# A change to a kernel

A Trainium2 kernel in raw Bass. Each change is traced through the code before it is run; then its result is given, and at the end why.

## The inputs

The reference program's inputs, by name, type and shape:

~~~text
x: float32 [1, 2048, 256]
ctx_1024: float32 [1, 1601, 256]
mask_Bx1xS2_bf1: bool [1, 1, 1601]
L0_attn_Wq: float32 [256, 256]
L0_attn_bq: float32 [256]
L0_attn_Wk: float32 [256, 256]
L0_attn_bk: float32 [256]
L0_attn_Wv: float32 [256, 256]
L0_attn_bv: float32 [256]
L0_attn_Wo: float32 [256, 256]
L0_attn_bo: float32 [256]
L0_attn_gamma: float32 [256]
L0_attn_beta: float32 [256]
L0_attn_W1: float32 [256, 1024]
L0_attn_b1: float32 [1024]
L0_attn_W2: float32 [1024, 256]
L0_attn_b2: float32 [256]
L0_xattn_Wq: float32 [256, 256]
L0_xattn_bq: float32 [256]
L0_xattn_Wk: float32 [256, 256]
L0_xattn_bk: float32 [256]
L0_xattn_Wv: float32 [256, 256]
L0_xattn_bv: float32 [256]
L0_xattn_Wo: float32 [256, 256]
L0_xattn_bo: float32 [256]
L0_ffn_wi: float32 [1024, 256]
L0_ffn_bi: float32 [1024]
L0_ffn_wo: float32 [256, 1024]
L0_ffn_bo: float32 [256]
L0_ffn_lora_A: float32 [8, 16, 256]
L0_ffn_lora_B: float32 [8, 1024, 16]
L0_ffn_gate_w: float32 [8, 256]
L0_ffn_gate_b: float32 [8]
L1_attn_qkv_w: float32 [768, 256]
L1_attn_qkv_b: float32 [768]
L1_attn_fc_w: float32 [256, 256]
L1_attn_fc_b: float32 [256]
L1_xattn_Wq: float32 [256, 256]
L1_xattn_bq: float32 [256]
L1_xattn_Wk: float32 [256, 256]
L1_xattn_bk: float32 [256]
L1_xattn_Wv: float32 [256, 256]
L1_xattn_bv: float32 [256]
L1_xattn_Wo: float32 [256, 256]
L1_xattn_bo: float32 [256]
L1_ffn_gate_w: float32 [256, 8]
L1_ffn_gate_b: float32 [8]
L1_ffn_w1: float32 [8, 256, 1024]
L1_ffn_b1: float32 [8, 1024]
L1_ffn_w2: float32 [8, 1024, 256]
L1_ffn_b2: float32 [8, 256]
~~~

## The kernel

This version passes the check below. Parts that the changes do not touch are left out, as marked.

~~~python
import concourse.bass as bass
from concourse import mybir
from contextlib import ExitStack
from functools import partial
F32 = mybir.dt.float32
BF16 = mybir.dt.bfloat16
U8 = mybir.dt.uint8
U32 = mybir.dt.uint32
I32 = mybir.dt.int32
ALU = mybir.AluOpType
ACT = mybir.ActivationFunctionType
AX = mybir.AxisListType
P = 128
S = 2048
D = 256
DT = D // P
# ... lines 17 to 20 left out
SH = 16
COLUMNS = 32
NSH = D // SH
GH = 4
NG = NSH // GH
QC = 512
NQ = S // QC
QT = QC // P
DFF = 1024
FT = DFF // P
E = 8
# ... lines 32 to 39 left out
BAND = 64
BAND_PARTS = ((0, P, 0), (P, 3 * P, 0), (3 * P, QC, P))
class Attention:
    def __init__(self, kind, keys, head_dim):
        self.kind, self.keys, self.head_dim = kind, keys, head_dim
        self.tiles = keys // P + (1 if kind == "band" else 0)
        self.halves = head_dim // SH
        self.heads = GH // self.halves
        self.units = self.heads // 2
        self.pairs = [len(self.key_tiles(c)) for c in range(NQ)]
        self.pairs_group = sum(self.pairs)
        self.jobs = [self.heads * QT * len(self.max_chunks(QT * c)) for c in range(NQ)]
        self.jobs_group = sum(self.jobs)
    def key_tiles(self, c):
        if self.kind == "band":
            return list(range(QT // 2))
        if self.kind == "causal":
            return list(range(min(self.tiles, QT * (c + 1))))
        return list(range(self.tiles))
    def first_query(self, c, kt):
        return max(kt - QT * c, 0) * P if self.kind == "causal" else 0
    def key_start(self, i):
        if self.kind == "band":
            return min(max(i * P - BAND, 0), self.keys - P)
        return i * P
    def max_chunks(self, t):
        if self.kind == "band":
            lo, hi = max(t * P - BAND, 0), min((t + 1) * P + BAND, S)
            return [(lo, hi - lo)]
        end = min(self.keys, (t + 1) * P) if self.kind == "causal" else self.keys
        return [(k, min(QC, end - k)) for k in range(0, end, QC)]
# ... lines 71 to 134 left out
def prepare(nc, t, c, x_tok, x_fm, masks, q_st, k_st, v_grp, load_weights):
    with ExitStack() as ctx:
        user = ctx.enter_context(nc.sbuf_tensor("user_mask", [1, CTX], U8))
        rows = ctx.enter_context(nc.sbuf_tensor("mask_rows", [1, 3, S], BF16))
        ones = ctx.enter_context(nc.sbuf_tensor("ones_bf", [P, P], BF16))
        done, s_x, s_user, s_rows, s_store, s_ones, s_ones_set, s_zeros = (
            ctx.enter_context(nc.semaphore(n)) for n in ("const_done", "load_x", "load_mask", "mask_rows",
# ... lines 142 to 205 left out
class RowNorm:
    def __init__(self, nc, name, sb, pb, sem, x_tok, x_fm, cst, gain=None):
# ... lines 208 to 212 left out
        self.ps = [pb(f"rn_ps{i}", [P, QC], F32) for i in range(2)] if x_fm is not None else None
# ... lines 214 to 220 left out
    def root(self, act, quad):
        q = slice(quad * 4, quad * 4 + 4)
# ... lines 223 to 225 left out
    def scale(self, dve, quad):
        q = slice(quad * 4, quad * 4 + 4)
# ... lines 228 to 252 left out
def load_stacks(sp, at, g, slot, q_st, k_st, parts_q, parts_k, s_load):
    for n, (qp, kp) in enumerate(zip(Q_PARTS, K_PARTS)):
        rows = slice(n, ROWS_SPLIT, len(Q_PARTS))
        for st, parts, part, length in ((q_st, parts_q, qp, S), (k_st, parts_k, kp, at.keys)):
            src = parts[part, bass.ds(g * GH * SH, GH * SH), 0:length]
# ... lines 258 to 260 left out
class GroupAhead:
    def __init__(self, nc, at, name, maxima, stacks, parts, s_load, mask, cst):
        self.at, self.maxima, self.stacks, self.parts, self.s_load, self.mask = at, maxima, stacks, parts, s_load, mask
# ... lines 264 to 276 left out
    def load(self, sp, part):
        if part == 0:
# ... lines 279 to 290 left out
class StepAhead:
# ... lines 292 to 302 left out
    def load(self, sp, part):
        self.maxima.load(sp, part)
# ... lines 305 to 312 left out
def project(nc, at, name, x_fm, kv_fm, kv_source, weights, value_rows, parts_q, parts_k, ahead, cst,
            clear_values=None):
    units = [(side, m, k, min(QC, n - k)) for m in range(DT) for side, n in ((0, S), (1, at.keys))
             for k in range(0, n, QC)]
    first = len(units) // DT
# ... lines 318 to 324 left out
    with ExitStack() as ctx:
        def sb(n, shape, dt):
            return ctx.enter_context(nc.sbuf_tensor(f"{name}_{n}", shape, dt))
# ... lines 328 to 335 left out
        ps_m = [ctx.enter_context(nc.psum_tensor(f"{name}_psm{i}", [P, QC], F32)) for i in range(2)]
        ps_v = ps_m + [ctx.enter_context(nc.psum_tensor(f"{name}_psv{i}", [P, QC], F32)) for i in range(2)]
# ... lines 338 to 344 left out
        def _(sp):
# ... lines 346 to 348 left out
            for u, (side, m, k, n) in enumerate(units):
# ... lines 350 to 355 left out
                dst = (parts_q, parts_k)[side]
# ... lines 357 to 364 left out
            for x in ahead.turn_at:
                if x >= entries_after(len(units) - 1).stop:
                    ahead.send(sp, x, s_read)
            for i in range(NS):
                sp.wait_ge(s_store[i], 16 * len(range(i, len(units), NS)))
            ahead.finish(sp)
        @block.tensor
        def _(pe):
            def entries(some):
                for x in some:
# ... lines 375 to 378 left out
                    ahead.product(pe, x, ps_m[x % 2], s_product)
# ... lines 380 to 389 left out
            for u, (side, m, k, n) in enumerate(units):
# ... lines 391 to 398 left out
                src = (x_fm, kv_fm)[side]
                if u >= NB:
                    pe.wait_ge(s_high, u - NB + 1)
                for t in range(DT):
                    mm = pe.matmul(ps[u % NB][:, 0:n], w_sb[:, side, t, m * P:(m + 1) * P], src[:, t, k:k + n],
# ... lines 404 to 406 left out
            entries(range(entries_after(len(units) - 1).stop, ahead.count))
        @block.scalar
        def _(act):
            act.wait_ge(weights.s_q, 32 * weights.loads)
            for u, (side, m, k, n) in enumerate(units):
# ... lines 412 to 414 left out
                act.activation(exact[:, u % 2, 0:n], ps[u % NB][:, 0:n], ACT.Identity,
                               bias=bias_sb[:, side, m:m + 1]).then_inc(s_exact, 1)
                if u >= NS:
                    act.wait_ge(s_store[u % NS], 16 * (u // NS))
                act.activation(parts[:, u % NS, 0, 0:n], ps[u % NB][:, 0:n], ACT.Identity,
                               bias=bias_sb[:, side, m:m + 1]).then_inc(s_high, 1)
        @block.gpsimd
        def _(pool):
# ... lines 423 to 427 left out
            for u, (side, m, k, n) in enumerate(units):
# ... lines 429 to 433 left out
        def _(dve):
            def low(u):
                n = units[u][3]
# ... lines 437 to 441 left out
            def entries(some):
                for x in some:
                    dve.wait_ge(s_product, x + 1)
                    ahead.reduce(dve, x, ps_m[x % 2], s_read, x + 1)
# ... lines 446 to 452 left out
            for u, (side, m, k, n) in enumerate(units):
# ... lines 454 to 466 left out
            low(len(units) - 1)
            entries(range(entries_after(len(units) - 1).stop, ahead.count))
class MaxStream:
    AHEAD = {"full": 84, "causal": 64, "band": 14}
    @staticmethod
    def sequence(at, groups):
        out, waiting = [], []
        for dg in range(groups):
            for c in range(NQ):
                jobs = [(h, a, i, k, n) for h in range(at.heads) for a in range(QT)
# ... lines 477 to 485 left out
    def windows(cls, at):
        one, two = cls.sequence(at, 1), cls.sequence(at, 2)
        ahead = cls.AHEAD[at.kind]
# ... lines 489 to 492 left out
    def spread(self, at):
        starts = {(0, c): sum(at.pairs[:c]) for c in range(NQ)}
        starts[(1, 0)] = at.pairs_group
        due = [(max(starts[step] - 1.5, 1), x + 1) for step, x in self.turn_at.items() if step in starts]
        due.append((at.pairs_group, len(self.entries)))
        knots = [(0, 0)]
        while knots[-1][0] < at.pairs_group:
# ... lines 500 to 506 left out
        self.places, done = [], 0
        for k in range(at.pairs_group):
# ... lines 509 to 513 left out
            self.places.append(row)
class BankRing:
    def __init__(self, at, body, end, turn_at, banks):
        self.banks = banks
        self.order = []
        for g in range(NG):
            stream, k = body if g < NG - 1 else end, 0
            for c in range(NQ):
                for i in range(at.pairs[c]):
                    self.order += [("max", g, x) for place in stream.places[k] for x in place]
                    if i == turn_at and g * NQ + c > 0:
                        self.order.append(("out", g * NQ + c - 1))
                    k += 1
        self.order.append(("out", NG * NQ - 1))
        self.index = {step: r for r, step in enumerate(self.order)}
    def bank(self, step):
        return self.banks[self.index[step] % len(self.banks)]
    def before(self, step):
        r = self.index[step] - len(self.banks)
        return self.order[r] if r >= 0 else None
    def same(self, groups):
        firsts = {self.index[("max", g, 0)] % len(self.banks) for g in groups}
        return len(firsts) == 1
class Maxima:
    def __init__(self, nc, at, name, sb, stacks, cst):
        self.at, self.cst = at, cst
        self.q_st, self.k_st = stacks
        self.columns = at.heads * QT
        self.part = sb(f"{name}_part_max", [P, self.columns, 4], F32)
# ... lines 543 to 549 left out
    def sent(self, engine, n):
        if type(n) is int and n < self.early:
            engine.wait_ge(self.s_early, 16 * self.at.heads * (n + 1))
        else:
            engine.wait_ge(self.s_sent, 16 * self.at.heads * (n + 1 - self.early))
    def product(self, pe, g, entry, bank, s_product):
        at, q_st, k_st, cst = self.at, self.q_st, self.k_st, self.cst
# ... lines 557 to 565 left out
        masked = at.kind == "band" or (at.kind == "causal" and k + w == (t + 1) * P)
        for half in range(at.halves):
            rows = ROW_MASK + 1 if half == 0 else ROWS_SPLIT
            j = at.halves * h + half
            for q in range(0, P, COLUMNS):
                start = t * P + q
                mm = pe.matmul(out[q:q + COLUMNS, :], q_st[0:rows, slot, j, start:start + COLUMNS],
                               k_st[0:rows, slot, j, k:k + w], start=(half == 0),
                               stop=(half == at.halves - 1 and not masked), skip_group_check=True)
        if masked:
            if at.kind == "band":
                m, edge = cst["band_q"][:, k - t * P + BAND:k - t * P + BAND + w], out
            else:
                m, edge = cst["causal_q"][:, :], bank[:, w - P:w]
            for q in range(0, P, COLUMNS):
                mm = pe.matmul(edge[q:q + COLUMNS, :], cst["ident_bf"][:, q:q + COLUMNS], m, start=False, stop=True,
                               skip_group_check=True)
        mm.then_inc(s_product, 1)
    def reduce(self, dve, g, entry, bank, s_read, count):
        dg, c = entry[1:3]
        n = (g + dg) * NQ + c
        if entry[0] == "turn":
            if not (type(n) is int and n == 0):
                self.sent(dve, n - 1)
            dve.tensor_copy(self.row[:, :], bank[:, :].bitcast(BF16)[0:self.columns, 0:P]).then_inc(s_read, 1)
            return
        h, a, i, k, w, last = entry[3:]
        dve.tensor_reduce(self.part[:, h * QT + a, i:i + 1], bank[:, 0:w], AX.X, ALU.max).then_inc(s_read, 1)
        if last:
            dve.wait_ge(s_read, count)
            dve.tensor_reduce(self.neg[:, :], self.part[:, :, 0:len(self.at.max_chunks(QT * c))], AX.X, ALU.max,
                              negate=True).then_inc(self.s_found, 1)
            dve.wait_ge(self.s_found, n + 1)
    def send(self, queue, s_sent, slot, c, s_read, count):
        queue.wait_ge(s_read, count)
        for h in range(self.at.heads):
            queue.dma_start(self.q_st[ROW_MAX:ROW_MAX + 1, bass.ds(slot, 1), self.at.halves * h,
                                   c * QC:(c + 1) * QC],
# ... lines 604 to 610 stand in the diff
    V_FIRST = 6 if at.kind == "band" else 2
    TURN_AT = 1 if at.kind == "band" else 2
    body.spread(at)
    end.spread(at)
    with ExitStack() as ctx:
        def sb(n, shape, dt):
            return ctx.enter_context(nc.sbuf_tensor(f"{name}_{n}", shape, dt))
        def pb(n, shape, dt):
            return ctx.enter_context(nc.psum_tensor(f"{name}_{n}", shape, dt))
        def sem(n):
            cst["semaphores"].append(nc.alloc_semaphore(f"{name}_{n}"))
            return cst["semaphores"][-1]
# ... lines 623 to 630 stand in the diff
        s_pv = sem("pv")
        s_vgrp = sem("vgrp")
        s_msc = sem("msc")
        s_mred = sem("mred")
        s_ocopy = sem("ocopy")
        s_turn = sem("turn")
        s_inv = sem("inv")
        s_norm = sem("norm")
        block = ctx.enter_context(nc.Block())
        def pairs_before(g, c):
            return g * at.pairs_group + sum(at.pairs[:c])
        def entries_before(g):
# ... lines 643 to 648 stand in the diff
            with sp.Fori(0, NG - 1) as g:
                sp.wait_ge(s_load, 16 * LOADS * (g + 1))
                sp.wait_ge(s_pv, 2 + pairs_before(g, 0))
                load_stacks(sp, at, g + 1, slot(g + 1), q_st, k_st, parts_q, parts_k, s_load)
            sp.wait_ge(s_pv, 2 + pairs_before(NG, 0))
# ... lines 654 to 660 stand in the diff
            def group(g, stream):
                pool.wait_ge(s_pv, 2 + pairs_before(g, 0))
                for some in (slice(0, V_FIRST), slice(V_FIRST, at.tiles)):
                    pool.tensor_copy(v_grp[:, some, :, 0:SH],
                                     v_tok[:, some, bass.ds(g * GH * SH, GH * SH)]
                                     .rearrange("p t (j d) -> p t j d", d=SH)).then_inc(s_vgrp, 1)
                for (dg, c), x in stream.turn_at.items():
                    maxima.send(pool, maxima.s_sent, slot(g + dg), c, s_mred, entries_before(g) + x + 1)
            for g in range(NG):
                group(g, body if g < NG - 1 else end)
# ... lines 671 to 680 stand in the diff
                        for q in range(0, P, COLUMNS):
                            pe.matmul(bank[q:q + COLUMNS, hh, :], cst["ident_bf"][:, q:q + COLUMNS],
                                      cst["band_k"][:, edge, :], start=True, stop=True, skip_group_check=True)
                        for n, (lo, hi, q0) in enumerate(BAND_PARTS):
                            key, qs = at.key_start(t + n), t * P + q0
                            for half in range(HALVES):
                                rows = ROW_MAX + 1 if half == 0 else ROWS_SPLIT
                                j = HALVES * h + half
                                for q in range(0, P, COLUMNS):
                                    mm = pe.matmul(bank[q:q + COLUMNS, hh, lo:hi],
                                                   k_st[0:rows, bass.ds(slot(g), 1), j, key + q:key + q + COLUMNS],
                                                   q_st[0:rows, bass.ds(slot(g), 1), j, qs:qs + hi - lo],
                                                   start=False, stop=True, skip_group_check=True)
                    else:
                        q0 = at.first_query(c, kt)
                        for q in range(0, P, COLUMNS):
                            key = kt * P + q
                            mm = pe.matmul(bank[q:q + COLUMNS, hh, q0:QC],
                                           k_st[0:ROW_MAX + 1, bass.ds(slot(g), 1), h, key:key + COLUMNS],
                                           q_st[0:ROW_MAX + 1, bass.ds(slot(g), 1), h, c * QC + q0:(c + 1) * QC],
                                           start=True, stop=True, skip_group_check=True)
                        if at.kind == "causal" and kt >= QT * c:
# ... lines 703 to 711 stand in the diff
                    if c == 0:
# ... lines 713 to 719 stand in the diff
                    for part, (lo, hi, q0) in enumerate(BAND_PARTS):
# ... lines 721 to 733 stand in the diff
                user = ring.before(step)
                if user is None:
                    return
                if user[0] == "out":
                    pe.wait_ge(s_norm, user[1] + 1)
                else:
                    pe.wait_ge(s_mred, entries_before(user[1]) + user[2] + 1)
            def turn_out(n):
                step = ("out", n)
                pe.wait_ge(s_ocopy, n + 2)
                bank_free(step)
                for a in range(QT):
                    mm = pe.transpose(ring.bank(step)[:, a * P:(a + 1) * P], o_raw[:, a * P:(a + 1) * P],
                                      cst["ident"][:, :])
                mm.then_inc(s_turn, 1)
            def group(g, stream, before):
                k = 0
                for c in range(NQ):
                    n = g * NQ + c
# ... lines 753 to 760 stand in the diff
                        if before is not None:
                            times_v(*before)
                        places[3]()
                        if i == TURN_AT and n > 0:
                            turn_out(n - 1)
                        before = (g, c, i, k, kt)
                        k += 1
                return before
            def entries(g, stream, place):
                for x in place:
                    stream_entry(g, stream, x)
            def stream_entry(g, stream, x):
                ahead = [i for i, e in enumerate(stream.entries) if e[1] == 1]
                if ahead and x == ahead[0]:
                    pe.wait_ge(s_load, 16 * LOADS * (g + 2))
                step = ("max", g, x)
                bank_free(step)
                maxima.product(pe, g, stream.entries[x], ring.bank(step), s_msc)
            before = None
            for g in range(NG):
                before = group(g, body if g < NG - 1 else end, before)
            times_v(*before)
            turn_out(NG * NQ - 1)
        @block.scalar
        def _(act):
            def copy_o(g, c):
                n = g * NQ + c
                act.wait_ge(s_pv, 2 + pairs_before(g, c + 1))
                act.wait_ge(s_turn, n + 1)
                act.activation(o_raw[:, :], ps_o[:, :], ACT.Copy).then_inc(s_ocopy, 1)
            def group(g, first=False):
                k = 0
# ... lines 793 to 815 stand in the diff
            def normalise(g, c, like):
                gg, cc = (g - 1, NQ - 1) if c < 0 else (g, c)
                n = g * NQ + c
                bank = ring.bank(("out", like * NQ + c))
                heads = bank[:, :].rearrange("p (a j d) -> p a j d", a=QT, j=GH)
                dve.wait_ge(s_turn, n + 2)
                if like * NQ + c > 0:
                    dve.wait_ge(s_norm, n)
                dve.reciprocal(inv_den[:, :, :, :], heads[:, :, :, SH:SH + 1]).then_inc(s_inv, 1)
                dve.wait_ge(s_inv, n + 1)
                dve.tensor_tensor(o_tok[:, cc * QT:(cc + 1) * QT, bass.ds(gg * GH * SH, GH * SH)]
                                  .rearrange("p a (j d) -> p a j d", d=SH), heads[:, :, :, 0:SH],
                                  inv_den[:, :, :, :].to_broadcast((P, QT, GH, SH)), ALU.mult).then_inc(s_norm, 1)
            def group(g, stream, like):
                k = 0
                for c in range(NQ):
                    for i in range(at.pairs[c]):
                        for place in stream.places[k]:
                            for x in place:
                                count = entries_before(g) + x + 1
                                dve.wait_ge(s_msc, count)
                                maxima.reduce(dve, g, stream.entries[x], ring.bank(("max", like, x)), s_mred, count)
                        if i == TURN_AT and not (like == 0 and c == 0):
                            normalise(g, c - 1, like)
                        k += 1
            group(0, body, 0)
            if ring.same(range(1, NG - 1)):
                with dve.Fori(1, NG - 1) as g:
                    group(g, body, 1)
            else:
                for g in range(1, NG - 1):
                    group(g, body, g)
            group(NG - 1, end, NG - 1)
            normalise(NG, -1, NG)
# ... lines 850 to 855 left out
def close_attention(nc, name, x_tok, dst, x_fm, o_tok, closing, keep, cst):
    with ExitStack() as ctx:
        def sb(n, shape, dt):
            return ctx.enter_context(nc.sbuf_tensor(f"{name}_{n}", shape, dt))
        def pb(n, shape, dt):
            return ctx.enter_context(nc.psum_tensor(f"{name}_{n}", shape, dt))
# ... lines 862 to 866 left out
        ps_o = [pb(f"pso{i}", [P, QC], F32) for i in range(2)]
        ps_y = [pb(f"psy{i}", [P, QC], F32) for i in range(2)]
        s_turn, s_fm, s_mm, s_base, s_y = map(sem, ("turn", "fm", "mm", "base", "y"))
        norm = RowNorm(nc, name, sb, pb, sem, dst, x_fm, cst, gain)
# ... lines 871 to 943 left out
        self.at, self.name, self.keep, self.mask = at, name, keep, mask
        self.parts_q, self.parts_k, self.values = parts_q, parts_k, values
class Plan:
    LEAD = 5
    TURN_AT = 2
    def __init__(self, segments):
        self.segments = segments
        self.steps = [(si, c, g) for si in range(len(segments)) for c in range(NQ) for g in range(NG)]
        self.pairs, self.first = [], []
        for s, (si, c, g) in enumerate(self.steps):
            self.first.append(len(self.pairs))
            self.pairs += [(s, i, kt) for i, kt in enumerate(segments[si].at.key_tiles(c))]
# ... lines 956 to 958 left out
        self.out_at = [self.first[s + 1] + (self.TURN_AT if s + 1 < len(self.steps) else 1)
# ... lines 960 to 964 left out
    def place_entries(self):
        placed, waiting = [], []
        for s, (si, c, g) in enumerate(self.steps):
# ... lines 968 to 970 left out
            start, end = (self.first[s - 1] - self.LEAD, self.first[s] - self.LEAD) if s else (-1, -1)
            weight, all_weight = 0, sum(j[4] + 60 for j in jobs)
            for x, job in enumerate(jobs):
                position = start + (end - start) * weight / all_weight
# ... lines 975 to 983 left out
        self.places = [[[] for _ in range(4)] for _ in range(self.total)]
        for x, (position, _) in enumerate(placed):
            if position >= 0:
                self.places[int(position)][int(4 * (position % 1))].append(x)
# ... lines 988 to 997 left out
    def close_chunks(self, project_next):
        for k, (si, c) in enumerate(self.chunks):
            start = self.out_at[NG * k + NG - 1]
# ... lines 1001 to 1013 left out
    def unit(self, pair, side, m, k, n):
        u = len(self.unit_list)
        self.unit_list.append((side, m, k, n))
        self.tasks[pair].append(("unit", u))
        self.tasks[pair + 1].append(("low", u))
    def project_keys(self, at):
        units = [(m, k, min(QC, at.keys - k)) for m in range(DT) for k in range(0, at.keys, QC)]
        for u, (m, k, n) in enumerate(units):
# ... lines 1022 to 1025 left out
    def set_ring(self, banks):
        self.banks, self.order = banks, []
        for p in range(self.total + 32):
            if p < self.total:
                self.order += [("max", x) for place in self.places[p] for x in place]
# ... lines 1031 to 1038 left out
class StepMaxima:
    def __init__(self, nc, plan, name, sb, q_st, k_st, masks, cst):
# ... lines 1041 to 1043 left out
        self.part = sb(f"{name}_part_max", [P, GH * QT, 4], F32)
# ... lines 1045 to 1055 left out
    def load(self, sp, s):
        si, c, g = self.plan.steps[s]
        seg = self.plan.segments[si]
        heads = slice(g * GH * SH, (g + 1) * GH * SH)
# ... lines 1060 to 1064 left out
        for n, (qp, kp) in enumerate(zip(Q_PARTS, K_PARTS)):
            rows = slice(n, ROWS_SPLIT, len(Q_PARTS))
            sp.dma_start(self.keys[s % 3][rows, :, 0:keys],
                         seg.parts_k[kp, heads, 0:keys].rearrange("(j d) n -> d j n", d=SH))\
                .then_inc(self.s_load[s % 3], 16)
            sp.dma_start(self.queries[rows, start:start + GH * QC].rearrange("p (j n) -> p j n", j=GH),
                         seg.parts_q[qp, heads, c * QC:(c + 1) * QC].rearrange("(j d) n -> d j n", d=SH))\
# ... lines 1072 to 1088 left out
    def reduce(self, dve, x, bank, s_read, count):
# ... lines 1090 to 1096 left out
        dve.tensor_reduce(self.part[:, h * QT + a, i:i + 1], bank[:, 0:w], AX.X, ALU.max).then_inc(s_read, 1)
        if last:
            dve.wait_ge(s_read, count)
            dve.tensor_reduce(self.neg[:, :], self.part[:, :, 0:i + 1], AX.X, ALU.max,
# ... lines 1101 to 1114 left out
def decoder_attention(nc, name, plan, maxima, q_st, x_tok, x_fm, ctx_fm, t, cst):
# ... lines 1116 to 1119 left out
    with ExitStack() as ctx:
        def sb(n, shape, dt):
            return ctx.enter_context(nc.sbuf_tensor(f"{name}_{n}", shape, dt))
# ... lines 1123 to 1127 left out
        prob = sb("prob", [P, 2, GH, QC], F32)
# ... lines 1129 to 1143 left out
        ps_s = [ctx.enter_context(nc.psum_tensor(f"{name}_ps_s{i}", [P, QC], F32)) for i in range(3)]
        plan.set_ring([ctx.enter_context(nc.psum_tensor(f"{name}_ps_m{i}", [P, QC], F32)) for i in range(4)])
        ps_o = ctx.enter_context(nc.psum_tensor(f"{name}_ps_o", [P, QC], F32))
        s_scores, s_prob, s_pv, s_msc, s_mred, s_ocopy, s_turn, s_inv_den, s_norm = map(
            sem, ("scores", "prob", "pv", "msc", "mred", "ocopy", "turn", "inv_den", "norm"))
# ... lines 1149 to 1159 left out
        def _(sp):
            def stored(u):
                sp.wait_ge(s_store[u % 2], 16 * (u // 2 + 1))
            def load(s):
                si, c, g = plan.steps[s]
                sp.wait_ge(s_scores, GH * plan.first[s - 2])
                if si == 1:
                    for u, (side, m, k, n) in enumerate(plan.unit_list):
                        if m == g * GH * SH // P and (side == "k" or k == c * QC):
                            stored(u)
                maxima.load(sp, s)
            def store(u):
                side, m, k, n = plan.unit_list[u]
# ... lines 1173 to 1175 left out
                dst = segments[1].parts_q if side == "q" else segments[1].parts_k
# ... lines 1177 to 1202 left out
        def _(pe):
            def bank_free(step):
# ... lines 1205 to 1207 left out
                kind = user[0]
                if kind == "max":
                    pe.wait_ge(s_mred, user[1] - plan.ahead + 1)
                elif kind == "out":
                    pe.wait_ge(s_norm, user[1] + 1)
                elif kind == "turn":
                    pe.wait_ge(s_ofm, user[1] * QT + user[2] + 1)
                elif kind == "prod":
                    pe.wait_ge(s_y, user[1] * QT + user[2] + 1)
                elif kind == "fm":
                    pe.wait_ge(s_xfm, user[1] * QT + user[2] + 1)
                elif kind == "unit":
                    pe.wait_ge(s_high, user[1] + 1)
                elif kind == "v":
# ... lines 1222 to 1226 left out
            def scores(p, h):
                s, i, kt = plan.pairs[p]
                n = GH * p + h
                if n >= len(ps_s):
                    pe.wait_ge(s_prob, n - len(ps_s) + 1)
                for k in range(0, P, COLUMNS):
                    mm = pe.matmul(ps_s[n % len(ps_s)][k:k + COLUMNS, :],
                                   maxima.key(s, h, ROW_MAX + 1, kt * P + k, COLUMNS),
                                   maxima.query(s, h, ROW_MAX + 1, 0, QC), start=True, stop=True)
                mm.then_inc(s_scores, 1)
            def times_v(p):
                s, i, kt = plan.pairs[p]
# ... lines 1239 to 1243 left out
                pe.wait_ge(s_prob, GH * (p + 1))
                n = plan.first[s + 1] - plan.first[s]
                for j in range(GH):
                    mm = pe.matmul(ps_o[32 * j:32 * j + 32, :], value_block(segments[si].values, kt, g * GH + j),
                                   prob[:, p % 2, j, :], start=(i == 0), stop=(i == n - 1), skip_group_check=True)
                mm.then_inc(s_pv, 1)
# ... lines 1250 to 1257 left out
            def turn_tokens(step):
                k, a = step[1:]
                pe.wait_ge(s_norm, NG * (k + 1))
# ... lines 1261 to 1286 left out
            def unit_product(step):
                side, m, k, n = plan.unit_list[step[1]]
# ... lines 1289 to 1292 left out
                if side == "q":
                    pe.wait_ge(s_xfm, (k // QC + 1) * QT)
                bank_free(step)
                src = x_fm if side == "q" else ctx_sb
                for d in range(DT):
                    for q in range(0, P, COLUMNS):
                        start = m * P + q
                        mm = pe.matmul(plan.bank(step)[q:q + COLUMNS, 0:n],
                                       w_sb[:, 0 if side == "q" else 1, d, start:start + COLUMNS],
# ... lines 1302 to 1312 left out
            for p in range(plan.total + 32):
                if p < plan.total:
# ... lines 1315 to 1317 left out
                    scores(p, 0)
                    maxima_products(plan.places[p][0])
                    scores(p, 1)
                    scores(p, 2)
                    maxima_products(plan.places[p][1])
                    scores(p, 3)
                    maxima_products(plan.places[p][2])
                if 1 <= p <= plan.total:
                    times_v(p - 1)
                if p < plan.total:
                    maxima_products(plan.places[p][3])
# ... lines 1329 to 1343 left out
        def _(act):
            def copy_o(s):
                act.wait_ge(s_pv, plan.first[s + 1])
# ... lines 1347 to 1349 left out
            def exponentials(p):
                for h in range(GH):
                    n = GH * p + h
                    act.wait_ge(s_scores, n + 1)
                    if p >= 2 and h == 0:
                        act.wait_ge(s_pv, p - 1)
                    act.activation(prob[:, p % 2, h, :], ps_s[n % len(ps_s)][:, :], ACT.Exp,
                                   scale=scale).then_inc(s_prob, 1)
# ... lines 1358 to 1376 left out
            def split(step):
                u = step[1]
                side, m, k, n = plan.unit_list[u]
                bias = bias_sb[:, 0 if side == "q" else 1, m:m + 1]
# ... lines 1381 to 1435 left out
        def _(dve):
# ... lines 1437 to 1443 left out
            def normalise(s):
                si, c, g = plan.steps[s]
                k = s // NG
                heads = plan.bank(("out", s))[:, :].rearrange("p (a j d) -> p a j d", a=QT, j=GH)
# ... lines 1448 to 1452 left out
                dve.reciprocal(inv_den[:, :, :, :], heads[:, :, :, SH:SH + 1]).then_inc(s_inv_den, 1)
                dve.wait_ge(s_inv_den, s + 1)
                dve.tensor_tensor(o_tok[:, k % 2, :, g * GH * SH:(g + 1) * GH * SH]
                                  .rearrange("p a (j d) -> p a j d", d=SH), heads[:, :, :, 0:SH],
# ... lines 1457 to 1497 left out
            for p in range(plan.total + 32):
                if p < plan.total:
                    for place in plan.places[p]:
# ... lines 1501 to 1517 left out
def gelu_ffn(nc, name, x_tok, z_tok, x_fm, weights, load_next, cst):
    with ExitStack() as ctx:
        def sb(n, shape, dt):
            return ctx.enter_context(nc.sbuf_tensor(f"{name}_{n}", shape, dt))
        def pb(n, shape, dt):
            return ctx.enter_context(nc.psum_tensor(f"{name}_{n}", shape, dt))
# ... lines 1524 to 1529 left out
        ps_h = [pb(f"psh{i}", [P, QC], F32) for i in range(4)]
        ps_y = [pb(f"psy{i}", [P, QC], F32) for i in range(2)]
        s_up, s_h, s_dn, s_y, s_base = map(sem, ("up", "h", "dn", "y", "base"))
        norm = RowNorm(nc, name, sb, pb, sem, x_tok, x_fm, cst)
# ... lines 1534 to 1606 left out
def route(nc, name, x_fm, weights, cols, gates, top, sums, spread, cst, load_more=lambda sp: None):
    lora = cols > E
    with ExitStack() as ctx:
        def sb(n, shape, dt):
            return ctx.enter_context(nc.sbuf_tensor(f"{name}_{n}", shape, dt))
# ... lines 1612 to 1697 left out
        def _(act):
            act.wait_ge(s_delta, 2)
            act.activation(delta[:, :, :], delta[:, :, :], ACT.Exp).then_inc(s_exp, 1)
# ... lines 1701 to 1706 left out
def lora_ffn(nc, name, x_tok, x_fm, gates, top, sums, spread, weights, load_next, cst):
    with ExitStack() as ctx:
        def sb(n, shape, dt):
            return ctx.enter_context(nc.sbuf_tensor(f"{name}_{n}", shape, dt))
# ... lines 1711 to 1726 left out
        UNITS = NQ * FT
# ... lines 1728 to 1731 left out
        def _(pe):
# ... lines 1733 to 1756 left out
            for u in range(UNITS):
# ... lines 1758 to 1767 left out
            second(UNITS - 1)
# ... lines 1769 to 1774 left out
        def _(act):
            act.wait_ge(s_w, 48)
            for u in range(UNITS):
# ... lines 1778 to 1795 left out
        def _(dve):
# ... lines 1797 to 1813 left out
            for u in range(UNITS):
# ... lines 1815 to 1828 left out
def place_tokens(nc, name, x_tok, gates, slots, tile_expert, x_slots, s_zero, s_scatter, cst, load_more):
    C = 2 * NT
    with ExitStack() as ctx:
        def sb(n, shape, dt):
            return ctx.enter_context(nc.sbuf_tensor(f"{name}_{n}", shape, dt))
# ... lines 1834 to 1836 left out
        before = sb("before", [P, P], F32)
# ... lines 1838 to 1844 left out
        end = sb("end", [P, E], F32)
# ... lines 1846 to 1864 left out
        def _(dve):
# ... lines 1866 to 1876 left out
            src, side, n = total[:, :, :], 0, 1
            while n < C:
                dst = upto[:, side, :, :]
                link(dve.tensor_copy(dst[:, 0:n, :], src[:, 0:n, :]))
                link(dve.tensor_tensor(dst[:, n:C, :], src[:, n:C, :], src[:, 0:C - n, :], ALU.add))
                src, side, n = dst, 1 - side, 2 * n
# ... lines 1883 to 1889 left out
            link(dve.tensor_copy(end[:, 0:1], tiles[:, 0:1]))
            for e in range(1, E):
                link(dve.tensor_tensor(end[:, e:e + 1], end[:, e - 1:e], tiles[:, e:e + 1], ALU.add))
            link(dve.tensor_tensor(base[:, :], end[:, :], tiles[:, :], ALU.subtract))
# ... lines 1894 to 1903 left out
            link(dve.tensor_tensor(
                past[:, :, :],
                ladder[0:1, 0:EXPERT_TILES].rearrange("p (n o) -> p n o", o=1).to_broadcast((1, EXPERT_TILES, E)),
                end[0:1, :].rearrange("p (o e) -> p o e", o=1).to_broadcast((1, EXPERT_TILES, E)), ALU.is_ge))
# ... lines 1908 to 1933 left out
def expert_ffn(nc, name, x_tok, top, slots, tile_expert, x_slots, y_slots, weights, s_expert, s_biases, s_scatter, out,
# ... lines 1935 to 1939 left out
    with ExitStack() as ctx:
        def sb(n, shape, dt):
            return ctx.enter_context(nc.sbuf_tensor(f"{name}_{n}", shape, dt))
# ... lines 1943 to 1950 left out
        part = sb("part", [P, 2, NT], F32)
# ... lines 1952 to 1967 left out
        s_part, s_first, s_sum, s_out = map(sem, ("part", "first", "sum", "out"))
# ... lines 1969 to 1977 left out
        def _(sp):
# ... lines 1979 to 1987 left out
            with sp.Fori(0, N - 2) as i:
# ... lines 1989 to 1998 left out
        def _(pe):
# ... lines 2000 to 2006 left out
            def up(i, first=False):
# ... lines 2008 to 2012 left out
                for hh in range(HALF):
                    for m in range(DT):
                        mm = pe.matmul(ps_h[hh][:, :], x_cols[:, m, :],
                                       w1_sb[:, bass.ds(e, 1), m, hh * QC:(hh + 1) * QC],
                                       start=(m == 0), stop=(m == DT - 1))
                    mm.then_inc(s_up, 1)
            def turn_h(i, first=False):
                for hh in range(HALF):
                    pe.wait_ge(s_hrow, HALF * i + hh + 1)
                    if not first:
                        pe.wait_ge(s_hcol, FT * i + FH * hh - FH)
                    for f in range(FH):
                        mm = pe.transpose(ps_t[hh][:, f * P:(f + 1) * P], h_rows[:, hh, f * P:(f + 1) * P],
# ... lines 2026 to 2038 left out
            with pe.Fori(0, N - 2) as i:
# ... lines 2040 to 2049 left out
        def _(act):
# ... lines 2051 to 2068 left out
            with act.Fori(0, N - 2) as i:
# ... lines 2070 to 2075 left out
        def _(pool):
            pool.sem_inc(s_y, 1)
            pool.sem_inc(s_stored, 16)
            for e in range(E):
                pool.wait_ge(s_expert[e], 32)
                pool.sem_inc(s_resident, 1)
# ... lines 2082 to 2090 left out
        def _(dve):
            dve.tensor_scalar(part[:, 1, :], top[:, :], 1.0, None, ALU.add).then_inc(s_part, 1)
            dve.wait_ge(s_part, 1)
            dve.reciprocal(part[:, 0, :], part[:, 1, :]).then_inc(s_part, 1)
            dve.wait_ge(s_part, 2)
            dve.tensor_tensor(part[:, 1, :], part[:, 0, :], top[:, :], ALU.mult).then_inc(s_part, 1)
            dve.wait_ge(s_biases, 32)
            def copy_h(i, first=False):
                for hh in range(HALF):
                    dve.wait_ge(s_up, HALF * i + hh + 1)
                    if not first:
                        dve.wait_ge(s_hturn, HALF * i + hh - 1)
                    dve.tensor_copy(h_rows[:, hh, :], ps_h[hh][:, :]).then_inc(s_hrow, 1)
# ... lines 2104 to 2110 left out
            with dve.Fori(0, N - 1) as i:
# ... lines 2112 to 2115 left out
            for t in range(NT):
                dve.wait_ge(s_two[t % DEPTH], 32 * (t // DEPTH + 1))
                dve.scalar_tensor_tensor(out=x_tok[:, t, :], in0=y_two[:, t % DEPTH, 0, :],
                                         scalar=part[:, 0, t:t + 1], in1=x_tok[:, t, :], op0=ALU.mult,
                                         op1=ALU.add).then_inc(s_first, 1)
                dve.wait_ge(s_first, t + 1)
                dve.scalar_tensor_tensor(out=x_tok[:, t, :], in0=y_two[:, t % DEPTH, 1, :],
                                         scalar=part[:, 1, t:t + 1], in1=x_tok[:, t, :], op0=ALU.mult,
# ... lines 2124 to 2129 left out
def decoder_kernel(nc, t, out):
    nc.disable_value_cache = True
    with ExitStack() as ctx:
        def sb(name, shape, dt, c=ctx):
            return c.enter_context(nc.sbuf_tensor(name, shape, dt))
# ... lines 2135 to 2162 left out
        def attention(at, name, kv_source, mask, keep, dst, gamma=None, beta=None, behind=lambda sp: None):
# ... lines 2164 to 2194 left out
        attention(Attention("causal", CTXP, 16), "x0", t["ctx_fm"], 1, 1, x_tok, behind=load_lora)
# ... lines 2196 to 2275 left out
def kernel(**inputs):
# ... lines 2277 to 2281 left out
    for name, a in _layout(inputs).items():
        a = np.ascontiguousarray(a)
        arrays[f"in_{name}"] = a
        t[name] = nc.dram_tensor(f"in_{name}", a.shape, mybir.dt.from_np(a.dtype), kind="ExternalInput").ap()
    out = nc.dram_tensor("out", (S, D), F32, kind="ExternalOutput").ap()
# ... lines 2287 to 2289 left out
~~~

## The check

Each version is built for the chip and then run in the instruction-level simulator with its race detector on. The run must end, and the outputs must be finite and agree with the reference within bounds. A version can fail by a data race, a semaphore race, a deadlock, NaN or inf, wrong values, a read of memory that it has not written, or a refusal by the build. The simulator fills memory that was never written with NaN and refuses most reads of bytes that still belong to an earlier tile.

## Change 1, to the kernel above

~~~diff
--- before.py
+++ after.py
@@ -604,7 +604,10 @@
                          self.row[h * QT:(h + 1) * QT, :]).then_inc(s_sent, 16)
 def attend(nc, at, name, v_tok, parts_q, parts_k, o_tok, stacks, maxima, s_load, closing, cst, behind):
     scale = float(at.head_dim) ** -0.5
-    HEADS, UNITS, HALVES = at.heads, at.units, at.halves
+    HEADS, HALVES = at.heads, at.halves
+    SINGLE = at.kind == "causal"
+    UNIT_HEADS, SCORE_BANKS, RING_BANKS = (1, 3, 4) if SINGLE else (2, 2, 3)
+    UNITS = HEADS // UNIT_HEADS
     q_st, k_st, v_grp = stacks
     _, body, end = MaxStream.windows(at)
     total = len(body.entries)
@@ -623,8 +626,8 @@
         inv_den = sb("inv_den", [P, QT, GH, 1], F32)
         o_raw = sb("o_raw", [P, QC], F32)
         prob = sb("prob", [P, 2, HEADS, QC], F32)
-        ps_s = [pb(f"ps_s{i}", [P, 2, QC], F32) for i in range(2)]
-        ring = BankRing(at, body, end, TURN_AT, [pb(f"ps_m{i}", [P, QC], F32) for i in range(3)])
+        ps_s = [pb(f"ps_s{i}", [P, UNIT_HEADS, QC], F32) for i in range(SCORE_BANKS)]
+        ring = BankRing(at, body, end, TURN_AT, [pb(f"ps_m{i}", [P, QC], F32) for i in range(RING_BANKS)])
         ps_o = pb("ps_o", [P, QC], F32)
         s_scores = sem("scores")
         s_prob = sem("prob")
@@ -643,6 +646,8 @@
             return g * total
         def slot(g):
             return g % 2
+        def side(g, k):
+            return (pairs_before(g, 0) + k if SINGLE else k) % 2
         @block.sync
         def _(sp):
             load_closing(sp, *closing)
@@ -654,7 +659,7 @@
             behind(sp)
         @block.gpsimd
         def _(pool):
-            pool.sem_inc(s_prob, 2)
+            pool.sem_inc(s_prob, SCORE_BANKS)
             pool.sem_inc(s_pv, 2)
             pool.sem_inc(s_ocopy, 1)
             pool.sem_inc(s_turn, 1)
@@ -671,10 +676,10 @@
         @block.tensor
         def _(pe):
             def scores(g, c, k, kt, u, un, between):
-                bank = ps_s[k % 2 if UNITS == 1 else u]
+                bank = ps_s[un % SCORE_BANKS]
                 pe.wait_ge(s_prob, un + 1)
-                for hh in range(2):
-                    h = 2 * u + hh
+                for hh in range(UNIT_HEADS):
+                    h = UNIT_HEADS * u + hh
                     if at.kind == "band":
                         t = QT * c + 2 * kt
                         edge = 1 if t == 0 else 2 if t + 2 == NT else 0
@@ -703,9 +708,11 @@
                             for q in range(0, P, COLUMNS):
                                 mm = pe.matmul(bank[q:q + COLUMNS, hh, q0:q0 + P], cst["ident_bf"][:, q:q + COLUMNS],
                                                cst["causal_k"][:, :], start=False, stop=True, skip_group_check=True)
-                    if hh == 0:
+                    if hh == 0 and not SINGLE:
                         between()
                 mm.then_inc(s_scores, 1)
+                if SINGLE:
+                    between()
             def times_v(g, c, i, k, kt):
                 if i == 0:
                     pe.wait_ge(s_ocopy, g * NQ + c + 1)
@@ -713,7 +720,7 @@
                         pe.wait_ge(s_vgrp, 2 * g + 1)
                 if c == (1 if at.kind == "band" else 0) and i == (0 if at.kind == "band" else V_FIRST):
                     pe.wait_ge(s_vgrp, 2 * g + 2)
-                pe.wait_ge(s_prob, 2 + UNITS * (pairs_before(g, 0) + k + 1))
+                pe.wait_ge(s_prob, SCORE_BANKS + UNITS * (pairs_before(g, 0) + k + 1))
                 n = at.pairs[c]
                 if at.kind == "band":
                     t = QT * c + 2 * kt
@@ -721,13 +728,13 @@
                         a = 2 * kt * P + q0
                         for j in range(GH):
                             mm = pe.matmul(ps_o[32 * j:32 * j + 32, a:a + hi - lo], v_grp[:, t + part, j, :],
-                                           prob[:, k % 2, j // HALVES, lo:hi], start=(i == 0 and part == 0),
+                                           prob[:, side(g, k), j // HALVES, lo:hi], start=(i == 0 and part == 0),
                                            stop=(i == n - 1), skip_group_check=True)
                 else:
                     q0 = at.first_query(c, kt)
                     for j in range(GH):
                         mm = pe.matmul(ps_o[32 * j:32 * j + 32, q0:QC], v_grp[:, kt, j, :],
-                                       prob[:, k % 2, j, q0:QC],
+                                       prob[:, side(g, k), j, q0:QC],
                                        start=(i == 0), stop=(i == n - 1), skip_group_check=True)
                 mm.then_inc(s_pv, 1)
             def bank_free(step):
@@ -753,8 +760,11 @@
                     maxima.sent(pe, n)
                     for i, kt in enumerate(at.key_tiles(c)):
                         places = [partial(entries, g, stream, place) for place in stream.places[k]]
+                        turns = [places[0], places[1]]
+                        if SINGLE:
+                            turns = [places[0], lambda: None, places[1], lambda: None]
                         for u in range(UNITS):
-                            scores(g, c, k, kt, u, UNITS * (pairs_before(g, 0) + k) + u, places[u])
+                            scores(g, c, k, kt, u, UNITS * (pairs_before(g, 0) + k) + u, turns[u])
                         if UNITS == 1:
                             places[1]()
                         places[2]()
@@ -793,23 +803,28 @@
                 for c in range(NQ):
                     for i in range(at.pairs[c]):
                         pair = pairs_before(g, 0) + k
-                        act.wait_ge(s_pv, pair + (2 if k == 0 and at.pairs_group % 2 else 1))
+                        act.wait_ge(s_pv, pair + (2 if k == 0 and at.pairs_group % 2 and not SINGLE else 1))
                         for u in range(UNITS):
                             un = UNITS * pair + u
                             act.wait_ge(s_scores, un + 1)
-                            bank = ps_s[k % 2 if UNITS == 1 else u]
+                            bank = ps_s[un % SCORE_BANKS if SINGLE else k % 2 if UNITS == 1 else u]
                             q0 = at.first_query(c, at.key_tiles(c)[i])
-                            act.activation(prob[:, k % 2, 2 * u:2 * u + 2, q0:QC], bank[:, :, q0:QC], ACT.Exp,
+                            heads = slice(UNIT_HEADS * u, UNIT_HEADS * (u + 1))
+                            act.activation(prob[:, side(g, k), heads, q0:QC], bank[:, :, q0:QC], ACT.Exp,
                                            scale=scale).then_inc(s_prob, 1)
                         if i == 0 and not (first and c == 0):
                             copy_o(g, c - 1)
                         k += 1
-            act.wait_ge(s_prob, 2)
+            act.wait_ge(s_prob, SCORE_BANKS)
             act.wait_ge(s_ocopy, 1)
             act.wait_ge(s_turn, 1)
             group(0, first=True)
-            with act.Fori(1, NG) as g:
-                group(g)
+            if SINGLE:
+                for g in range(1, NG):
+                    group(g)
+            else:
+                with act.Fori(1, NG) as g:
+                    group(g)
             copy_o(NG, -1)
         @block.vector
         def _(dve):
~~~

### Trace

1. The hunks, in order.
- Hunk 1: adds `SINGLE` (causal only), `UNIT_HEADS, SCORE_BANKS, RING_BANKS` = (1, 3, 4) or (2, 2, 3), and `UNITS = HEADS // UNIT_HEADS`.
- Hunk 2: `ps_s` and the ring take their PSUM shapes and counts from these names.
- Hunk 3: new `side(g, k)`, the slot index of `prob`.
- Hunk 4: the first credit on `s_prob` becomes `SCORE_BANKS`.
- Hunk 5: the PE score bank becomes `ps_s[un % SCORE_BANKS]`; the head loop runs over `UNIT_HEADS`.
- Hunk 6: for `SINGLE`, `between()` moves after `then_inc(s_scores, 1)`.
- Hunk 7: the `s_prob` wait of `times_v`.
- Hunk 8: `prob[:, side(g, k), ...]` in both matmuls of `times_v`.
- Hunk 9: `turns` replaces `places[u]`.
- Hunk 10: ACT's `s_pv` wait, bank, `prob` slot and head slice, opening `s_prob` wait, and an unrolled group loop for `SINGLE`.

2. Shapes and PSUM space. For `Attention("causal", CTXP, 16)`: halves 1, heads 4, so `UNITS` = 4 and `turns` has four items. Banks: 3 score tiles `[P, 1, 512]` fp32 of one bank each, 4 ring, 1 `ps_o`, total 8. Before: 2×2 + 3 + 1 = 8. The Trainium skill, "PSUM — Partial Sum Buffer", gives 8 banks of 2 KiB per partition, so the total fits exactly. Other kinds keep 2×2 + 3 + 1.

3. Non-causal kinds: do PE and ACT still pick the same bank? `HEADS // 2` equals `at.units`. With `UNITS` = 2, PE has `un % 2` = `(2·pair + u) % 2` = u, and ACT has u. With `UNITS` = 1, PE has `(g·pairs_group + k) % 2` and ACT has `k % 2`. For band, pairs = `QT // 2` = 2 per chunk, `pairs_group` = 8, even. For full, every chunk has `tiles` pairs, so `pairs_group` = 4·tiles, even. Both reduce to `k % 2`. `side` reduces to `k % 2`, and `g + k if SINGLE else k` parses as a conditional that skips the sum, so a register `g` in `act.Fori` is not used for the slot. ACT's bank expression likewise skips `un % SCORE_BANKS`. Credits stay 2. These calls agree on both engines.

4. Causal score banks. PE: `pe.wait_ge(s_prob, un + 1)`; `s_prob` = 3 + exponentials finished. un = 0, 1, 2 need values 1, 2, 3, met by the credit; banks 0, 1, 2. un = 3 needs 4, so exp 0 has finished with bank 0. un = 50 uses bank 2, needs 51, so 48 exps (0..47) are done, and 47 % 3 = 2 was the last reader. In general un − 2 exps done covers reader un − 3. ACT waits `s_scores ≥ un + 1`, one increment per unit on the last matmul; "TensorE: Matmul & The Clock Gate" states that matmuls end in program order, so the single increment covers the unit. ACT's `un` is a Python int because the loop is unrolled for `SINGLE`, so the list index is legal. With `hh` = 0 only, `bank[q:q+32, 0, q0:QC]` lies within `[P, 1, 512]`, and ACT reads `bank[:, :, q0:QC]` of shape [128, 1, n] into `prob[:, side, u:u+1, q0:QC]`, also [128, 1, n]. Reader and writer of each bank are ordered both ways.

5. `prob` slots. Writes for global pair p go to slot p % 2. `times_v` waits `s_prob ≥ 3 + 4(p + 1)`: for p = 0, value 7 means exps 0..3, all four heads; for p = 9, value 43 means exps 0..39. It reads slot `side(g, k)` with the `g, k` stored in `before`, the same parity as ACT's. Overwrite: ACT waits `s_pv ≥ pair + 1`; `s_pv` = 2 + finished `times_v`. pair 2 needs 3, so `times_v(0)` is done with slot 0. At a group start with odd `pairs_group`, the old extra wait existed because `k` restarted at slot 0; the global parity alternates now, so pair p − 2 is the last reader and `pair + 1` is enough. CTXP is left out, so the parity is unknown; both cases close.

6. Credit as a semaphore race? `s_prob` is raised by Pool once (3), then by ACT. ACT opens with `act.wait_ge(s_prob, SCORE_BANKS)`, so no ACT increment precedes the credit. PE waits for 1, 2, 3 are met only by the credit, since exp 0 itself follows the credit. Each later value has one increment that reaches it.

7. Deadlock, run by hand for pair p. PE order: scores 4p, `places[0]`, scores 4p+1, scores 4p+2, `places[1]`, scores 4p+3, `places[2]`, `times_v(p−1)`, `places[3]`, perhaps `turn_out`. Scores 4p+3 needs exp 4p. Exp 4p needs scores 4p (issued) and `times_v(p−2)`, issued during pair p−1. `times_v(p−1)` needs exps up to 4p−1, whose scores lie earlier. At a chunk start s: ACT runs the exps of s, then `copy_o(g, c−1)`, waiting `s_pv ≥ 2 + s`, that is `times_v(s−1)`, issued at the end of pair s. PE then issues scores of pair s+1; unit 4(s+1)+3 needs exp 4(s+1), which follows `copy_o` on ACT, and `copy_o` depends only on work PE issued earlier. Its `s_turn ≥ n + 1` wait points at a `turn_out` issued at i == 2 of the previous chunk, also earlier. `times_v(s)` waits `s_ocopy`, met by that copy. Last trip: `times_v(*before)`, `copy_o(NG, -1)`, `turn_out(15)` chain in that order. No cycle forms.

8. Stream entries. All four places run once per pair in the order 0, 1, 2, 3 (`if UNITS == 1` is false for 4), the order `BankRing.order` and DVE's `group` use. Entries wait on `s_mred`, `s_norm`, `s_load` and, in lines left out of `product`, further semaphores. SP's load for g+1 waits `s_pv ≥ 2 + pairs_before(g, 0)`, met by the credit for g = 0 and reached by `times_v` in pair 0 of group g for the later ones; the places before that point (0, 1, 2 of k = 0) are the same set as before. Moving `between()` after the increment releases ACT earlier and touches different banks, so it adds no dependency.

9. Ring of four. `before(step)` looks back `len(self.banks)` = 4 steps and `bank_free` waits on that user's reader: step r = 4 uses bank 0 and waits on step 0. DVE's loop uses `like` = 1 only if `ring.same(range(1, 3))` holds for 4 banks; `normalise(g, -1, like)` in that loop uses `("out", 3)` for g = 1 and g = 2. The true step for g = 2 is `("out", 7)`. Group 1 and group 2 have identical step lists, so offsets from each group's start are equal. `("max", g, 0)` sits at a fixed offset in each, so equal residues give equal banks. Group 0 lacks the c = 0 output, but `("out", 3)` lies inside group 1. Otherwise the unrolled branch runs. The banks match either way.

10. Causal values. Head h = u for u = 0..3, rows and mask matmuls are unchanged: `start=True` per quadrant clears that bank's bits, then the mask adds on columns q0..q0+127, just written. Each head now owns its bank for the unit, as each `hh` did. `times_v` reads `prob[..., j, q0:QC]` with the same `first_query`, so only written columns are read.

11. Weighing. No step led to a fault. The riskiest new accesses are PE's reuse of `ps_s[un % 3]`, closed by `pe.wait_ge(s_prob, un + 1)` with the credit of 3, and ACT's overwrite of `prob[:, side(g, k)]` at a group boundary, closed by `act.wait_ge(s_pv, pair + 1)` under global parity. PSUM is at exactly 8 banks. The version is expected to pass.

Verdict before the run: it passes the check (chance of passing: 88 in 100).

### Result

The version passed the check. It also gave the right result on a Trainium2 chip.

## Why change 1 passed

A near version deadlocked:

~~~text
DeadlockException: Deadlock detected!
simulate(): machine quiescent with 43 timeline(s) still parked — deadlock:
  core 0 I-10599: parked on SemWait { wait: SyncWait { sync_type: semaphore, id: 145, ant_name: Some("x0_att_prob"), wait_mode: sem_ge_imm, wait_value: Some(152), wait_reg: None }, receive_overhead_ns: 29 }
  core 0 I-17018: parked on SemWait { wait: SyncWait { sync_type: semaphore, id: 146, ant_name: Some("x0_att_pv"), wait_mode: sem_ge_imm, wait_value: Some(39), wait_re
~~~

From that version to this one:

~~~diff
--- before.py
+++ after.py
@@ -647,4 +647,6 @@
         def slot(g):
             return g % 2
+        def side(g, k):
+            return (pairs_before(g, 0) + k if SINGLE else k) % 2
         @block.sync
         def _(sp):
@@ -727,5 +729,5 @@
                         for j in range(GH):
                             mm = pe.matmul(ps_o[32 * j:32 * j + 32, a:a + hi - lo], v_grp[:, t + part, j, :],
-                                           prob[:, k % 2, j // HALVES, lo:hi], start=(i == 0 and part == 0),
+                                           prob[:, side(g, k), j // HALVES, lo:hi], start=(i == 0 and part == 0),
                                            stop=(i == n - 1), skip_group_check=True)
                 else:
@@ -733,5 +735,5 @@
                     for j in range(GH):
                         mm = pe.matmul(ps_o[32 * j:32 * j + 32, q0:QC], v_grp[:, kt, j, :],
-                                       prob[:, k % 2, j, q0:QC],
+                                       prob[:, side(g, k), j, q0:QC],
                                        start=(i == 0), stop=(i == n - 1), skip_group_check=True)
                 mm.then_inc(s_pv, 1)
@@ -802,5 +804,5 @@
                     for i in range(at.pairs[c]):
                         pair = pairs_before(g, 0) + k
-                        act.wait_ge(s_pv, pair + (2 if k == 0 and at.pairs_group % 2 else 1))
+                        act.wait_ge(s_pv, pair + (2 if k == 0 and at.pairs_group % 2 and not SINGLE else 1))
                         for u in range(UNITS):
                             un = UNITS * pair + u
@@ -809,5 +811,5 @@
                             q0 = at.first_query(c, at.key_tiles(c)[i])
                             heads = slice(UNIT_HEADS * u, UNIT_HEADS * (u + 1))
-                            act.activation(prob[:, k % 2, heads, q0:QC], bank[:, :, q0:QC], ACT.Exp,
+                            act.activation(prob[:, side(g, k), heads, q0:QC], bank[:, :, q0:QC], ACT.Exp,
                                            scale=scale).then_inc(s_prob, 1)
                         if i == 0 and not (first and c == 0):
~~~

The tightest place is the first pair of a group. With `SINGLE` there are four score units on three banks, so PE's fourth unit needs the first exponential of its own pair, while `times_v` of the previous pair is issued only after all four units.

The near version kept the wait `pair + 2` when `k == 0` and `pairs_group` is odd. The message names semaphores, not engines. I-10599 waits for `x0_att_prob` ≥ 152, likely `pe.wait_ge(s_prob, un + 1)` with un = 151 = 4·37 + 3; that needs 152 − 3 = 149 exponentials, the last being unit 148, the first of pair 37. I-17018 waits for `x0_att_pv` ≥ 39 = 37 + 2, likely ACT ahead of unit 148; that needs `times_v` of pair 36, behind unit 151 on PE. The cycle follows from the code and would hang a chip too (not run).

`and not SINGLE` lowers the wait to 38, met by `times_v` of pair 35. `side(g, k)` makes that safe: pair 36 uses slot 0, pair 37 slot 1. With `k % 2` both would use slot 0. The original kernel holds the same `+ 2` wait, but with two units on two banks no score waits on its own pair.

The trace in hindsight. The forecast was right. Steps 5 and 7 decided it: step 5 showed that global parity makes `pair + 1` enough, and step 7 showed that unit 4p+3 needs exponential 4p, which needs only `times_v(p−2)`. The trace treated the lowered wait as merely safe and never noted that the old `+ 2` would have closed a cycle. The parity left open in step 5 is settled by the near version's message: 152 and 39 give `pairs_group` = 37, odd, so the boundary case was live. Step 8 rested on left-out lines of `product`; the pass shows no cycle there.

To carry over. When a pair gets more score units than there are PSUM score banks, its last unit waits on an exponential of the same pair, so check every ACT wait ahead of that exponential, group-boundary cases included, against work that PE issues later. If such a wait is lowered, recount which `times_v` last read the `prob` slot.
